# A change to a kernel

A Trainium2 kernel in raw Bass. Each change is traced through the code before it is run; then its result is given, and at the end why.

## The inputs

From the reference program:

~~~python
kernel_name = 'mk_prb_d2_jaxref_r4_0341c4'
~~~

The reference program's inputs, by name, type and shape:

~~~text
L0_attn_hidden_states: float32 [1, 4096, 256]
L0_attn_c_attn_w: float32 [256, 768]
L0_attn_c_attn_b: float32 [768]
L0_attn_c_proj_w: float32 [256, 256]
L0_attn_c_proj_b: float32 [256]
L0_ffn_kernel: bfloat16 [256, 256]
L0_ffn_input_scale: float32 [1]
L0_ffn_kernel_scale: float32 [1]
L0_ffn_bias: bfloat16 [256]
L1_attn_Wqkv: float32 [256, 768]
L1_attn_Wproj: float32 [256, 256]
L1_ffn_n1_w: float32 [256]
L1_ffn_n2_w: float32 [256]
L1_ffn_wq: float32 [256, 256]
L1_ffn_wk: float32 [256, 256]
L1_ffn_wv: float32 [256, 256]
L1_ffn_wo: float32 [256, 256]
L1_ffn_qn_w: float32 [16]
L1_ffn_kn_w: float32 [16]
L1_ffn_gate_w: float32 [4, 256]
L1_ffn_e0_up: float32 [512, 256]
L1_ffn_e0_down: float32 [256, 512]
L1_ffn_e1_w1: float32 [512, 256]
L1_ffn_e1_w2: float32 [512, 256]
L1_ffn_e1_down: float32 [256, 512]
L1_ffn_e2_l1: float32 [512, 256]
L1_ffn_e2_l2: float32 [512, 512]
L1_ffn_e2_l3: float32 [512, 512]
L1_ffn_e2_l4: float32 [256, 512]
L1_ffn_e3_down: float32 [256, 256]
L1_ffn_e3_up: float32 [512, 256]
L1_ffn_e3_out: float32 [256, 512]
~~~

## The kernel

This version passes the check below. Parts that the changes do not touch are left out, as marked.

~~~python
from contextlib import ExitStack
import numpy as np
import concourse.bass as bass
from concourse import mybir
F32 = mybir.dt.float32
BF16 = mybir.dt.bfloat16
F16 = mybir.dt.float16
U32 = mybir.dt.uint32
F32R = mybir.dt.float32r
ALU = mybir.AluOpType
ACT = mybir.ActivationFunctionType
AX = mybir.AxisListType
P = 128
TOKENS, DIM = 4096, 256
HEADS, HEAD_DIM = 16, 16
STRIP = 512
STRIPS = TOKENS // STRIP
BLOCKS = STRIP // P
DC = DIM // P
GROUP = 4
GROUPS = HEADS // GROUP
GCOL = 32
# ... lines 23 to 30 left out
NSTR = TOKENS // STRIDE
# ... lines 32 to 60 left out
def _build(nc, ctx, d, out):
# ... lines 62 to 99 left out
    with ExitStack() as st1:
# ... lines 101 to 177 left out
        def embed_pe():
# ... lines 179 to 189 left out
            for s in range(STRIPS):
                high_low = xt[s % 2]
                pe.wait_ge(xt_split, s + 1)
                for b in range(BLOCKS):
                    tok = slice(b * P, (b + 1) * P)
# ... lines 195 to 280 left out
        def embed_dve():
# ... lines 282 to 350 left out
            for s in range(STRIPS):
                vt = ves[s % 2]
                for half in range(2):
# ... lines 354 to 356 left out
                    for i in range(2):
                        b = 2 * half + i
                        dve.tensor_tensor(
                            vt[:, b, :].rearrange("p (h n) -> p h n", n=GCOL)[:, :, 0:HEAD_DIM],
# ... lines 361 to 377 left out
                    m.then_inc(part_low_set, 1)
                if s + 1 < STRIPS:
                    low(s + 1)
                for half in range(2):
                    y = ys[half]
                    dve.wait_ge(y_copied, 2 * s + half + 1)
                    chain.then(dve.tensor_tensor(y[:], y[:], bias8[:].unsqueeze(1).broadcast_to([P, 2, DIM]), ALU.add))
                    chain.settle()
                    dve.wait_ge(based, s + 1)
                    x_half = xs[s % 3][:, 2 * half:2 * half + 2, :]
                    dve.tensor_tensor(x_half, x_half, y[:], ALU.add).then_inc(summed, 1)
                if s + 1 < STRIPS:
                    quantise(s + 1)
        def embed_pool():
            pool.memset(ones[:], 1.0).then_inc(ones_filled, 1)
            for tile in ves:
                pool.memset(tile[:], 1.0).then_inc(ones_set, 1)
            def base(s):
                pool.wait_ge(normed, s + 1)
                x = xs[s % 3]
                for b in range(BLOCKS):
                    m = pool.tensor_tensor(x[:, b, :], x[:, b, :], bproj[:], ALU.add)
                m.then_inc(based, 1)
            pool.wait_ge(weights_in, 7 * 16)
            base(0)
            for s in range(STRIPS):
                if s + 1 < STRIPS:
                    base(s + 1)
        embed_sp()
        embed_pe()
        embed_act()
        embed_dve()
        embed_pool()
        stage_end([(gemm8_done, 2 * STRIPS), (y_copied, 2 * STRIPS), (summed, 2 * STRIPS), (part_low_set, 2 * STRIPS), (ones_stored, 16),
                   (v_stored[0], 64 * 4), (v_stored[1], 64 * 4), (parts_stored, 32 * STRIPS),
                   (base_stored[0], 16 * 3), (base_stored[1], 16 * 3), (base_stored[2], 16 * 2)])
    queries_in, ao_stored = [sem(f"queries_in{i}") for i in range(8)], [sem(f"aos_stored{i}") for i in range(2)]
    pv_copied, negated = sem("pv_copied"), sem("negated")
    def attend(jobs, stage, splits, past):
        sparse = jobs == (0,)
        held = 4 if sparse else 8
        groups = [(a, g) for a in jobs for g in range(GROUPS)]
        units = [(a, g, j if n % 2 == 0 else STRIPS - 1 - j) for n, (a, g) in enumerate(groups) for j in range(STRIPS)]
        sizes = [NSTR // P + 1 if sparse else BLOCKS * (j + 1) for _, _, j in units]
        ends = list(np.cumsum(sizes).tolist())
        total = ends[-1]
        def tiles_of(n):
            j = units[n][2]
            if sparse:
                return [("strided", 2 * i + odd, b) for i in range(PAIRS) for b in range(BLOCKS) for odd in range(2)] + [
                    ("local", odd, b) for b in range(0, BLOCKS, 2) for odd in range(2)]
            return [(kc, 2 * i + odd, b) for kc in range(j + 1) for i in range(PAIRS) for b in range(BLOCKS) for odd in range(2)]
        def lead(n):
            if sparse:
                return sizes[0] + 2
            if n >= len(units) - STRIPS:
                return sizes[n] + 4
            return min(max(sizes) + 4, 10 + int((2 * BLOCKS * (ends[n] - sizes[n])) ** 0.5))
        order = []
        ahead = [(n, t) for n in range(len(units)) for t in tiles_of(n)]
        at = 0
        def emit_tiles(goal):
            nonlocal at
            while at < min(goal, len(ahead)):
                n, tile = ahead[at]
                first_tile = at == 0 or ahead[at - 1][0] != n
                if first_tile:
                    order.append(("queries", n + 1, None))
                order.append(("tile", n, tile))
                of_unit = at - 4 * (ends[n] - sizes[n])
                if of_unit == 5 and n >= 1:
                    order.append(("hand", n - 1, None))
                at += 1
                if at == 4 * ends[n]:
                    order.append(("negate", n, None))
                    if n == len(units) - 1:
                        order.append(("hand", n, None))
        for n in range(len(units)):
            emit_tiles(4 * (ends[n] - sizes[n] + lead(n)))
            emit_tiles(4 * ends[n] + 6)
# ... lines 458 to 473 stand in the diff
            if kind in ("tile", "hand", "out"):
                side_at[kind, n, what] = len(side_at)
        with ExitStack() as st:
            keys_in, values_in, str_in = ([sem(f"{k}_{stage}_in{i}") for i in range(2)] for k in ("keys", "values", "strided"))
            first_keys_in = sem(f"first_keys_{stage}_in")
            masks_in, bias_set = sem(f"masks_{stage}_in"), sem(f"after_bias_{stage}_set")
            side_filled, side_freed = sem(f"side_filled_{stage}"), sem(f"side_freed_{stage}")
            scored, exp_done, weighed = (sem(f"{k}_{stage}") for k in ("scored", "exp_done", "weighed"))
            split_done = sem(f"split_{stage}")
            compacted = sem("strided_keys_set") if sparse else None
            keys = [sbuf(st, f"keys_{stage}_{i}", [P, PAIRS, TOKENS], F32R) for i in range(2)]
            values = [sbuf(st, f"values_{stage}_{i}", [P, TOKENS // P, GROUP * GCOL]) for i in range(2)]
            queries = [sbuf(st, f"queries_{stage}_{i}", [P, PAIRS, STRIP], F32R) for i in range(held)]
            probs = [sbuf(st, f"probs_{stage}_{i}", [P, 2, STRIP]) for i in range(6)]
            maxes = [sbuf(st, f"maxes_{stage}_{i}", [P, GROUP * BLOCKS, STRIPS]) for i in range(2)]
            neg = sbuf(st, f"neg_{stage}", [P, GROUP * BLOCKS])
            neg_parts = [sbuf(st, f"neg_parts_{stage}_{i}", [P, 2, MROWS, PAIRS, BLOCKS], F32R) for i in range(2)]
            neg_rows = [sbuf(st, f"neg_rows_{stage}_{i}", [MROWS * GROUP * BLOCKS, P], F32R) for i in range(2)]
            outs = [sbuf(st, f"outs_{stage}_{i}", [P, STRIP]) for i in range(2)]
            recips = [sbuf(st, f"recips_{stage}_{i}", [P, BLOCKS, GROUP]) for i in range(2)]
            aos = [sbuf(st, f"aos_{stage}_{i}", [P, BLOCKS, GROUP * HEAD_DIM]) for i in range(2)]
            masks = []
            masked_scores = [sbuf(st, f"masked_scores_{stage}_{i}", [P, STRIP]) for i in range(2)]
            if not sparse:
                causal_add = sbuf(st, "causal_add", [P, STRIP], BF16)
                eye2 = sbuf(st, "eye2_bf", [P, 2, P], BF16)
                tri_key2 = sbuf(st, "tri_key2", [P, 2, P], BF16)
                halves = [(eye2, "c_ident_bf"), (tri_key2, "c_tri_key")]
            if sparse:
                after_add = sbuf(st, "after_add", [P, 2 * NSTR - P // STRIDE], F16)
                str_keys = [sbuf(st, f"str_keys_{i}", [P, PAIRS, NSTR], F32R) for i in range(2)]
                str_values = [sbuf(st, f"str_values_{i}", [P, NSTR // P, GROUP * GCOL]) for i in range(2)]
                mask_q = sbuf(st, "mask_q", [P, P // STRIDE], F16)
                eye2 = sbuf(st, "eye2_h", [P, 2, P], F16)
                mask_k2 = sbuf(st, "mask_k2", [P, 2, 2 * P * STRIDE - STRIP], F16)
                after_bias = sbuf(st, "after_bias", [P, 1])
                tri0_q2 = sbuf(st, "tri0_q2", [P, 2, P], F16)
                tri0_k2 = sbuf(st, "tri0_k2", [P, 2, P], F16)
                masks = [(mask_q, "c_mask_q")]
                halves = [(eye2, "c_ident_h"), (mask_k2, "c_mask_k"), (tri0_q2, "c_tri0_q"), (tri0_k2, "c_tri0_k")]
            mask_loads = len(masks) + 2 * len(halves) + 4
            def load_keys(queue, group, tokens, loaded):
                a, g = groups[group]
                for odd in range(2):
                    for i, (_, part) in enumerate(TERMS):
                        src = parts_d[a][part][DIM + g * GROUP * HEAD_DIM:DIM + (g + 1) * GROUP * HEAD_DIM, tokens]
                        first_row = odd * HALF + i * HEAD_DIM
                        queue.dma_start(keys[group % 2][first_row:first_row + HEAD_DIM, :, tokens].bitcast(F32),
                                        src.rearrange("(h o e) t -> o e h t", o=2, e=HEAD_DIM)[odd]).then_inc(loaded, 16)
            def load_values(queue, group):
                a, g = groups[group]
                queue.dma_start(values[group % 2][:], v_d[a][g].rearrange("(b p) n -> p b n", p=P)).then_inc(values_in[group % 2], 16)
                if sparse:
                    queue.dma_start(str_values[group % 2][:], v_d[a][g].rearrange("(c p e) n -> p c e n", p=P, e=STRIDE)
                                    [:, :, STRIDE - 1, :]).then_inc(str_in[group % 2], 16)
            def attend_sp():
                def load_queries(n):
                    a, g, j = units[n]
                    if n >= held:
                        sp.wait_ge(weighed, ends[n - held])
                    for odd in range(2):
                        for i, (part, _) in enumerate(TERMS):
                            src = parts_d[a][part][g * GROUP * HEAD_DIM:(g + 1) * GROUP * HEAD_DIM, j * STRIP:(j + 1) * STRIP]
                            first_row = odd * HALF + i * HEAD_DIM
                            sp.dma_start(queries[n % held][first_row:first_row + HEAD_DIM, :, :].bitcast(F32),
                                         src.rearrange("(h o e) t -> o e h t", o=2, e=HEAD_DIM)[odd]).then_inc(queries_in[n % 8], 16)
                def load_split(i):
                    tiles, loaded, chunks = splits
                    src, high, _ = chunks[i]
                    if i >= 2:
                        sp.wait_ge(split_done, i - 1)
                    sp.dma_start(tiles[i % 2][:, 0:high.shape[1]], src).then_inc(loaded[i % 2], 16)
                for tile, name in masks:
                    sp.dma_start(tile[:], d[name]).then_inc(masks_in, 16)
                for tile, name in halves:
                    for odd in range(2):
                        sp.dma_start(tile[odd * HALF:(odd + 1) * HALF, :, :], d[name][:, 0:tile.shape[2]].rearrange("(a r) n -> r a n", r=HALF)).then_inc(masks_in, 16)
                for tile in keys:
                    for odd in range(2):
                        first_row = odd * HALF + TROWS
                        sp.dma_start(tile[first_row:first_row + MROWS, :, :].bitcast(F32), ones_d).then_inc(masks_in, 16)
                if sparse:
                    load_keys(sp, 0, slice(0, TOKENS), first_keys_in)
                    load_queries(0)
                else:
                    load_keys(sp, 0, slice(0, STRIP), first_keys_in)
                    load_queries(0)
                for kind, n, what in order:
# ... lines 562 to 565 left out
                    elif kind == "hand":
                        sp.wait_ge(side_freed, side_at[kind, n, what] + 1)
# ... lines 568 to 571 left out
                    elif kind == "out":
                        a, g, j = units[n]
                        sp.wait_ge(side_freed, side_at[kind, n, what] + 1)
                        cols = slice(g * GROUP * HEAD_DIM, (g + 1) * GROUP * HEAD_DIM)
                        sp.dma_start(rows_of(ao_d[a], j)[:, :, cols], aos[n % 2][:]).then_inc(ao_stored[n % 2], 16)
            def wait_keys(n):
                group = n // STRIPS
                if group == 0:
                    pe.wait_ge(first_keys_in, 96)
                    if not sparse and n >= 1:
                        pe.wait_ge(keys_in[0], 96)
                else:
                    pe.wait_ge(keys_in[group % 2], 96 * (group // 2 + (1 if group % 2 or not sparse else 0)))
            def attend_pe():
                def rows(h, n):
                    return slice(h % 2 * HALF, h % 2 * HALF + n)
                def add_masks(banks, mask, start, stop):
                    for part in range(2):
                        for odd, bank in banks:
                            own = slice(odd * HALF, (odd + 1) * HALF)
# ... lines 592 to 595 left out
                    return m
                pe.wait_ge(masks_in, 16 * mask_loads)
                for kind, n, what in order:
                    if kind not in ("tile", "hand", "out", "unit", "score", "weigh"):
                        continue
                    a, g, j = units[n]
                    k, q = keys[n // STRIPS % 2], queries[n % held]
                    v = values[n // STRIPS % 2]
                    if kind in ("tile", "hand", "out"):
                        e = side_at[kind, n, what]
                        bank = psum[:, 5 + e % 3, :]
                        if e >= 3:
                            pe.wait_ge(side_freed, e - 2)
                    if kind == "tile":
                        kc, h, b = what
                        if what == tiles_of(n)[0]:
                            pe.wait_ge(queries_in[n % 8], 128 * ((past + n) // 8) + 96)
                            wait_keys(n)
                            if sparse:
                                pe.wait_ge(compacted, 2 * (n // STRIPS + 1))
                        if kc == "strided":
                            m = pe.matmul(bank, q[rows(h, TROWS), h // 2, b * P:(b + 1) * P], str_keys[n // STRIPS % 2][rows(h, TROWS), h // 2, :],
                                          start=True, stop=True)
                        elif kc == "local":
                            add_masks([(h, bank)], tri0_q2, True, False)
                            for i in range(PAIRS):
                                for block in (b, b + 1):
                                    own, col = j * STRIP + block * P, (2 * i + block - b) * P
                                    m = pe.matmul(bank[:, col:col + P], q[rows(h, TROWS), i, block * P:(block + 1) * P],
                                                  k[rows(h, TROWS), i, own:own + P], start=False, stop=(i == PAIRS - 1 and block > b))
                        else:
                            width = (b + 1) * P if kc == j else STRIP
                            m = pe.matmul(bank[:, 0:width], q[rows(h, TROWS), h // 2, b * P:(b + 1) * P],
                                          k[rows(h, TROWS), h // 2, kc * STRIP:kc * STRIP + width], start=True, stop=True)
                        m.then_inc(side_filled, 1)
                    elif kind == "hand":
                        pe.wait_ge(negated, past + n + 1)
                        pe.transpose(bank[0:MROWS * GROUP * BLOCKS, 0:P], neg_parts[n % 2][:].bitcast(F32).rearrange("p o s h b -> p (o s h b)"),
                                     ident[:]).then_inc(side_filled, 1)
                    elif kind == "out":
                        pe.wait_ge(pv_copied, past + n + 1)
                        for b in range(BLOCKS):
                            m = pe.transpose(bank[:, b * P:(b + 1) * P], outs[n % 2][:, b * P:(b + 1) * P], ident[:])
                        m.then_inc(side_filled, 1)
                    elif kind == "unit":
                        pe.wait_ge(queries_in[n % 8], 128 * ((past + n) // 8 + 1))
                    elif kind == "score":
                        m_at, c, h = what
                        i = 2 * m_at + h // 2
                        at2 = 2 * (i % 2)
                        if h % 2 == 0 and i >= 2:
                            pe.wait_ge(exp_done, i - 1)
                        if h % 2 == 0:
                            continue
                        pair = [psum[:, at2, :], psum[:, at2 + 1, :]]
                        if not sparse:
                            diagonal = c >= BLOCKS * j
                            first_col = max(0, c - BLOCKS * j) * P
                            for odd in range(2):
                                own, full = rows(odd, SROWS), pair[odd]
                                m = pe.matmul(full[:, first_col:STRIP], k[own, h // 2, c * P:(c + 1) * P], q[own, h // 2, first_col:STRIP],
                                              start=True, stop=not diagonal)
                            if diagonal:
                                m = add_masks([(odd, full[:, first_col:first_col + P]) for odd, full in enumerate(pair)], tri_key2, False, True)
                        elif c < NSTR // P:
                            before = j * STRIP - c * P * STRIDE
                            partly = -STRIP < before < P * STRIDE
                            for odd in range(2):
                                own, full = rows(odd, SROWS), pair[odd]
                                m = pe.matmul(full, str_keys[n // STRIPS % 2][own, h // 2, c * P:(c + 1) * P], q[own, h // 2, :],
                                              start=True, stop=not partly)
                            if partly:
                                m = add_masks(list(enumerate(pair)), mask_k2[:, :, before:before + STRIP], False, True)
                        else:
                            add_masks(list(enumerate(pair)), tri0_k2, True, False)
                            for b in range(BLOCKS):
                                at = j * STRIP + b * P
                                for odd, full in enumerate(pair):
                                    own = rows(odd, SROWS)
                                    m = pe.matmul(full[:, b * P:(b + 1) * P], k[own, h // 2, at:at + P], q[own, h // 2, b * P:(b + 1) * P],
# ... lines 676 to 683 stand in the diff
                            if n >= 1:
# ... lines 685 to 703 stand in the diff
                        act.wait_ge(first_keys_in, 96)
                        act.wait_ge(masks_in, 16 * mask_loads)
                    else:
                        act.wait_ge(keys_in[group % 2], 96 * (group // 2 + group % 2))
                    if group >= 2:
                        act.wait_ge(weighed, ends[STRIPS * (group - 1) - 1])
                    for odd in range(2):
                        own = slice(odd * HALF, odd * HALF + SROWS)
                        act.activation(str_keys[group % 2][own, :, :], keys[group % 2][own, :, STRIDE - 1::STRIDE].bitcast(F32),
                                       ACT.Copy).then_inc(compacted, 1)
                if sparse:
                    compact(0)
                    act.wait_ge(bias_set, 1)
                for n, (a, g, j) in enumerate(units):
                    if sparse and n % STRIPS == STRIPS - 3 and n // STRIPS + 1 < len(groups):
                        compact(n // STRIPS + 1)
                    for c in range(sizes[n]):
                        m_at = ends[n] - sizes[n] + c
                        first_col = 0 if sparse else max(0, c - BLOCKS * j) * P
                        hidden = sparse and c < NSTR // P and j * STRIP - c * P * STRIDE <= -STRIP
                        extra = {"bias": after_bias[:, 0:1]} if hidden else {}
                        for half in range(2):
                            i = 2 * m_at + half
                            at2 = 2 * (i % 2)
                            act.wait_ge(scored, i + 1)
                            if i >= 6 and half == 0:
                                act.wait_ge(weighed, m_at - 2)
                            act.activation(probs[i % 6][:, :, first_col:STRIP], psum[:, at2:at2 + 2, first_col:STRIP],
                                           ACT.Exp, scale=SCALE, **extra).then_inc(exp_done, 1)
                    act.wait_ge(weighed, ends[n])
                    if n >= 2:
                        act.wait_ge(side_filled, side_at["out", n - 2, None] + 1)
                    act.activation(outs[n % 2][:], psum[:, 4, :], ACT.Copy).then_inc(pv_copied, 1)
            def attend_dve():
                if sparse:
                    dve.memset(after_bias[:], NEG0 * SCALE).then_inc(bias_set, 1)
                    chain.then(dve.memset(after_add[:, 0:NSTR - P // STRIDE], 0.0))
                    chain.then(dve.memset(after_add[:, NSTR:], NEG0))
                    dve.wait_ge(masks_in, 16 * mask_loads)
                    chain.then(dve.tensor_copy(after_add[:, NSTR - P // STRIDE:NSTR], mask_q[:]))
                else:
                    chain.then(dve.memset(causal_add[:], 0.0))
                    chain.settle()
                    chain.then(dve.tensor_copy(causal_add[:, STRIP - P:STRIP], tri_query[:]))
                chain.settle()
                for kind, n, what in order:
                    if kind == "tile":
                        kc, h, b = what
                        a, g, j = units[n]
                        e = side_at[kind, n, what]
                        bank, mx = psum[:, 5 + e % 3, :], maxes[n % 2]
                        dve.wait_ge(side_filled, e + 1)
                        if kc in ("strided", j):
                            width, mask = STRIP, None
                            if kc == "strided":
                                first = (STRIPS * BLOCKS - 1 - BLOCKS * j - b) * P // STRIDE
                                mask = after_add[:, first:first + NSTR]
                            else:
                                width = (b + 1) * P
                                mask = causal_add[:, STRIP - width:STRIP]
                            if e >= 2:
                                dve.wait_ge(side_freed, e - 1)
                            m = dve.tensor_tensor_reduce(out=masked_scores[e % 2][:, 0:width], in0=bank[:, 0:width], in1=mask, scale=1.0, scalar=-3e38,
                                                         op0=ALU.add, op1=ALU.max,
                                                         accum_out=mx[:, h * BLOCKS + b, 0:1] if sparse else mx[:, h * BLOCKS + b, kc:kc + 1])
                        elif kc == "local":
                            m = dve.tensor_reduce(mx[:].rearrange("p (h o b) s -> p o h b s", o=2, b=BLOCKS)[:, h, :, b:b + 2, 1],
                                                  bank.rearrange("p (h b n) -> p h b n", h=PAIRS, b=2), AX.X, ALU.max)
                        else:
                            m = dve.tensor_reduce(mx[:, h * BLOCKS + b, kc:kc + 1], bank, AX.X, ALU.max)
                        m.then_inc(side_freed, 1)
                    elif kind == "negate":
                        a, g, j = units[n]
                        mx, n3 = maxes[n % 2], neg_parts[n % 2]
                        dve.wait_ge(side_freed, side_at["tile", n, tiles_of(n)[-1]] + 1)
                        if n >= 2:
                            dve.wait_ge(side_filled, side_at["hand", n - 2, None] + 1)
                        high = n3[:, :, 0].rearrange("p o h b -> p h o b")
                        low = n3[:, :, 1].rearrange("p o h b -> p h o b")
                        negs = neg[:].rearrange("p (h o b) -> p h o b", o=2, b=BLOCKS)
                        chain.then(dve.tensor_reduce(neg[:], mx[:, :, 0:2 if sparse else j + 1], AX.X, ALU.max, negate=True))
# ... lines 785 to 788 left out
                    elif kind == "hand":
                        e = side_at[kind, n, what]
# ... lines 791 to 794 left out
                    elif kind == "out":
                        e = side_at[kind, n, what]
# ... lines 797 to 805 left out
            def attend_pool():
                tiles, loaded, chunks = splits
                def load(group):
                    if group == 1:
                        pool.wait_ge(weighed, ends[0])
                    else:
                        pool.wait_ge(weighed, ends[STRIPS * (group - 1) - 1])
                    load_keys(pool, group, slice(0, TOKENS), keys_in[group % 2])
                    load_values(pool, group)
                if not sparse:
                    load_keys(pool, 0, slice(STRIP, TOKENS), keys_in[0])
# ... lines 817 to 831 left out
            stage_end([(side_freed, len(side_at)), (side_filled, len(side_at)), (weighed, total), (pv_copied, past + len(units)),
# ... lines 833 to 836 left out
    attend((0,), "sparse", (stage3, [sem(f"stage3_in{i}") for i in range(2)], [
# ... lines 838 to 840 left out
    with middle_early, ExitStack() as st3:
# ... lines 842 to 882 left out
        parts_order.append((STRIPS - 1, 2))
# ... lines 884 to 897 left out
        for s in range(STRIPS):
            if s + 1 < STRIPS:
                root_order += [("ln", s + 1), ("rms", s + 1)]
            if s >= 1:
                root_order.append(("heads", s - 1))
        root_order.append(("heads", STRIPS - 1))
# ... lines 904 to 948 left out
        def middle_pe():
# ... lines 950 to 984 left out
            def project(s, a, weight):
                xt = xts[a - 1]
                pe.wait_ge(x_split, 2 * s + a)
                for b in range(BLOCKS):
                    tok = slice(b * P, (b + 1) * P)
# ... lines 990 to 1109 left out
        def middle_dve():
# ... lines 1111 to 1191 left out
            def make_lows(s, a):
# ... lines 1193 to 1196 left out
                for half in range(2):
                    dve.wait_ge(part_high_set, 2 * k + half + 1)
                    fs = slice(2 * half, 2 * half + 2)
# ... lines 1200 to 1280 left out
    with ExitStack() as st5:
# ... lines 1282 to 1308 left out
        for name, n_in, n_out, first_col in (
                ("e0_down", HID, DIM, MASKED), ("e2_l2", HID, HID, 0), ("e1_down", HID, DIM, MASKED), ("e3_down", DIM, DIM, 0),
                ("e2_l3", HID, HID, 0), ("e3_up", DIM, HID, 0), ("e2_l4", HID, DIM, MASKED), ("e3_out", HID, DIM, MASKED)):
            late_chunks += matrix(st5, name, d["L1_ffn_" + name], n_in, n_out, first_col)
# ... lines 1313 to 1318 left out
        for name, _, _, n_out, _, gate in layers:
            first_h.append(first_h[-1] + n_out * (2 if gate else 1))
            first_g.append(first_g[-1] + n_out)
# ... lines 1322 to 1326 left out
        for s in range(STRIPS):
# ... lines 1328 to 1331 left out
            if s + 1 < STRIPS:
                o_order.append(("router", s + 1, 0))
# ... lines 1334 to 1718 left out
~~~

## The check

Each version is built for the chip and then run in the instruction-level simulator with its race detector on. The run must end, and the outputs must be finite and agree with the reference within bounds. A version can fail by a data race, a semaphore race, a deadlock, NaN or inf, wrong values, a read of memory that it has not written, or a refusal by the build. The simulator fills memory that was never written with NaN and refuses most reads of bytes that still belong to an earlier tile.

## Change 1, to the kernel above

~~~diff
--- before.py
+++ after.py
@@ -458,16 +458,16 @@
             order.append(("unit", n, None))
             for c in range(sizes[n]):
                 m = ends[n] - sizes[n] + c
-                emit_tiles(4 * (m + lead(n)) + 2)
                 for h in range(GROUP):
                     order.append(("score", n, (m, c, h)))
-                    if n >= 1 and c == 1 and h == 3:
-                        order.append(("out", n - 1, None))
-                    if h % 2 == 1:
-                        emit_tiles(4 * (m + lead(n)) + (2, 4)[h // 2])
-                if c >= 1:
-                    order.append(("weigh", n, (m - 1, c - 1)))
-            order.append(("weigh", n, (m, c)))
+                if n >= 1 and c == 1:
+                    order.append(("out", n - 1, None))
+                for half in range(2):
+                    emit_tiles(4 * (m + lead(n)) + 2 * half + 2)
+                    if c >= 1:
+                        order.append(("weigh", n, (m - 1, c - 1, half)))
+            order.append(("weigh", n, (m, c, 0)))
+            order.append(("weigh", n, (m, c, 1)))
         order.append(("out", len(units) - 1, None))
         side_at = {}
         for kind, n, what in order:
@@ -676,8 +676,8 @@
                                                   start=False, stop=(b == BLOCKS - 1))
                         m.then_inc(scored, 1)
                     else:
-                        m_at, c = what
-                        if c == 0:
+                        m_at, c, half = what
+                        if c == 0 and half == 1:
                             pe.wait_ge(values_in[n // STRIPS % 2], 16 * (n // STRIPS // 2 + 1))
                             if sparse:
                                 pe.wait_ge(str_in[n // STRIPS % 2], 16 * (n // STRIPS // 2 + 1))
@@ -685,19 +685,24 @@
                                 pe.wait_ge(pv_copied, past + n)
                         pe.wait_ge(exp_done, 2 * m_at + 2)
                         local = sparse and c == NSTR // P
-                        for b in (range(BLOCKS) if local else (None,)):
+                        first_col = max(half * STRIP // 2 if c else 0, 0 if sparse else (c - BLOCKS * j) * P)
+                        last_col = (half + 1) * STRIP // 2 if c else half * STRIP
+                        if first_col >= last_col:
+                            continue
+                        for b in (range(first_col // P, last_col // P) if local else (None,)):
                             for h in range(GROUP):
                                 own_rows = slice(h * GCOL, (h + 1) * GCOL)
                                 if local:
                                     cols, vt = slice(b * P, (b + 1) * P), v[:, BLOCKS * j + b, own_rows]
                                 elif sparse:
-                                    cols, vt = slice(0, STRIP), str_values[n // STRIPS % 2][:, c, own_rows]
+                                    cols, vt = slice(first_col, last_col), str_values[n // STRIPS % 2][:, c, own_rows]
                                 else:
-                                    cols, vt = slice(max(0, c - BLOCKS * j) * P, STRIP), v[:, c, own_rows]
+                                    cols, vt = slice(first_col, last_col), v[:, c, own_rows]
                                 m = pe.matmul(psum[own_rows, 4, cols], vt, probs[(2 * m_at + h // 2) % 6][:, h % 2, cols],
                                               start=(c == 0), stop=(c == sizes[n] - 1 and b in (None, BLOCKS - 1)),
                                               skip_group_check=True)
-                        m.then_inc(weighed, 1)
+                        if half == 1:
+                            m.then_inc(weighed, 1)
             def attend_act():
                 def compact(group):
                     if group == 0:
~~~

### Trace

1. The diff, hunk by hunk.
 - Order list: the `emit_tiles(4 * (m + lead(n)) + 2)` before the scores goes. All four score entries come first, then `("out", n - 1)` at `c == 1`. Then come `emit +2`, weigh half 0, `emit +4`, weigh half 1. The unit's last chunk gets two entries. This touches the indices in `side_at`, hence banks 5 to 7 and `masked_scores[e % 2]`.
 - Weigh unpacking: a third field `half`. The waits on `values_in`, `str_in` and `pv_copied` run only at `c == 0 and half == 1`.
 - Weigh body: column bounds `first_col` and `last_col`, a `continue` on an empty range, and split column slices in PSUM bank 4 and `probs`. `weighed` is incremented only at `half == 1`.

2. Column ranges, dense, j = 0, sizes 4.
 - c = 0: half 0 gives first 0, last 0, so `continue`. Half 1 gives 0..512.
 - c = 1: half 0 gives max(0, 128) = 128..256, half 1 gives 256..512.
 - c = 2: half 0 gives 256..256, skipped; half 1 gives 256..512.
 - c = 3: half 0 gives 384 >= 256, skipped; half 1 gives 384..512.
 - The old slices were 0.., 128.., 256.. and 384..512, so each union is the same. For j = 3, c = 5, the bound (5-12)*128 is negative and the halves are 0..256 and 256..512. The last trip, c = 15, gives 384..512. No column is doubled or lost.

3. Sparse ranges. The strided score fills a 512-wide bank with `str_keys[..., :]`, and `after_add[:, first:first + NSTR]` is matched with `width = STRIP`, so NSTR = 512 and sizes are 5. For c = 1..3 the halves are 0..256 and 256..512. The local chunk c = 4 has `range(0, 2)`, then `range(2, 4)`, so blocks 0, 1, 2, 3 come once each, with `v[:, BLOCKS * j + b, ...]` unchanged.

4. Do the PSUM flags survive the split? `start=(c == 0)` now runs only in half 1 of c = 0, over all 512 columns of quadrant h (`own_rows` is 32 rows). If half 0 of c = 0 had run with start as well, the second start would have cleared the bits of the first, since the Trainium skill's PSUM page says that such a matmul clears the whole bank on the quadrants it writes. The empty range prevents that. Each h has its own quadrant, so four starts do not clear each other. All later matmuls use `start=False` on columns whose bits c = 0 set, and therefore add. `stop` at the last chunk: dense half 0 is skipped at c = 4j+3; sparse half 0 has b in {0, 1}, so stop falls on b = 3 as before.

5. Is `m` the right instruction for `m.then_inc(weighed, 1)`? Half 1 is never empty: its largest first_col is 384. `m` is then the last h = 3 matmul of the half. One increment per chunk leaves `(weighed, total)` right. Half 0 matmuls are issued earlier, and the Trainium skill's tensor engine page states that matmuls start and end in program order, so the increment covers both halves.

6. Reads of `probs`. Both halves meet `pe.wait_ge(exp_done, 2 * m_at + 2)` before any matmul. ACT writes columns from `max(0, c - BLOCKS * j) * P`; c = 4j+1 writes from 128 and half 0 reads from 128, so no unwritten byte is read. Overwrite of `probs[i % 6]`: at m_at = 3, ACT waits for `weighed` >= 1, which is chunk 0 with both halves ended. At m_at = 10 it waits for 8, which covers chunk 7. Slots 20 % 6 = 2 and 14 % 6 = 2 belong to chunks 10 and 7, so the wait fits.

7. Bank 4 between units. ACT copies after `weighed` >= `ends[n]`. The first write of unit n+1 is c = 0, half 1, which waits for `pv_copied`; c = 0, half 0 writes nothing. Values are likewise first read in half 1, after their wait. Could half 0 of c = 1 come earlier? It stands one position later in the same PE queue. Closed.

8. Score/exp cycle. Score m, h = 2, waits for `exp_done` >= 2m, so for both exps of chunk m-1. These need `weighed` >= m-3. The PE has by then issued half 1 of chunk m-2. At m = 5: exps of chunk 4 need weighed 2, and chunks 0..3 are issued. No cycle.

9. Does the later emission starve anything? The score needs the hand of its own unit. By the `unit` entry, after `emit_tiles(4 * ends[n] + 6)`, tile index 4*ends[n]+5 is in the order, the one with `of_unit == 5` that appends `hand n`; for the last unit the hand follows its last tile. These calls precede the chunk loop and are unchanged. After the loop body the goals equal the old ones.

10. Do the tiles wait on something not yet issued? A tile of unit n needs its queries, loaded after `weighed` >= `ends[n - held]`. In sparse, lead is 7: the first tile of unit 8 is index 160, reached at m = 33 (goal 162), inside unit 6. Queries for 8 need `ends[4]` and the `queries` 9 entry needs `ends[5]` = 30; weigh entries through chunk 31 are already issued there. Compact for group 1 sits before unit 5 on ACT. At both new emit points the number of finished weigh chunks in the PE order is the old one (for c >= 1, m-2 is the last), so no load wait is newly unmet.
 - Dense, at unit 15 the lead of 36 reaches into unit 19; `queries` 20 needs `ends[12]`, long past.

11. `out` moves two tiles earlier. It waits for `pv_copied` >= past + n; ACT makes that copy after the last weigh of unit n-1, issued before unit n, and before the exps of unit n. The scores of c = 1 ahead of it are the same ones as before. It needs `side_freed` >= e-2, which DVE gives by walking the same `order`. ACT's copy of unit n waits for out n-2, placed in unit n-1 at c = 1. The smallest size is 4, so c = 1 always exists. No cycle.

12. Changed side indices. PE bank `5 + e % 3`, DVE `masked_scores[e % 2]` and its wait `side_freed` >= e-1 all come from one `side_at`. With e = 7, bank 6 was last used by entry 4 and the wait is for 5 frees, so entry 4 is done. The slot 7 % 2 was last used by entry 5 or earlier, and the wait for 6 frees covers it. A shift in e changes no distance. Entry count is unchanged for `stage_end`.

13. Other readers of the changed tuple. DVE handles tile, negate, hand and out; printed SP branches handle hand and out. SP lines 562 to 565 and pool lines 817 to 831 are left out, and nothing printed there unpacks a weigh entry. The DVE bodies of hand and out are left out too.

14. Operand legality: outputs are at most 512 fp32 columns in one bank, output partitions start at 0/32/64/96, and moving and output widths match (`cols` is used for both). `first_col` in the PE function is assigned afresh in each branch before use.

15. Weighing. No fault was found. The riskiest new access is the partial accumulation into bank 4 by half 0; it is closed by `last_col = (half + 1) * STRIP // 2 if c else half * STRIP`, which keeps one full-width start, and by the increment only in half 1. The forecast is a pass.

Verdict before the run: it passes the check (chance of passing: 93 in 100).

### Result

The version passed the check. It also gave the right result on a Trainium2 chip.

## Why change 1 passed

A near version produced NaN or inf:

~~~text
NonfiniteError: recips_dense_0 has 640 nonfinite elements, 1.953125%
~~~

From that version to this one:

~~~diff
--- before.py
+++ after.py
@@ -678,5 +678,5 @@
                     else:
                         m_at, c, half = what
-                        if c == 0 and half == 0:
+                        if c == 0 and half == 1:
                             pe.wait_ge(values_in[n // STRIPS % 2], 16 * (n // STRIPS // 2 + 1))
                             if sparse:
@@ -686,6 +686,6 @@
                         pe.wait_ge(exp_done, 2 * m_at + 2)
                         local = sparse and c == NSTR // P
-                        first_col = max(half * STRIP // 2, 0 if sparse else (c - BLOCKS * j) * P)
-                        last_col = (half + 1) * STRIP // 2
+                        first_col = max(half * STRIP // 2 if c else 0, 0 if sparse else (c - BLOCKS * j) * P)
+                        last_col = (half + 1) * STRIP // 2 if c else half * STRIP
                         if first_col >= last_col:
                             continue
~~~

The weak place is the opening of the accumulation in PSUM bank 4. All halves share `start=(c == 0)`. The line `last_col = (half + 1) * STRIP // 2 if c else half * STRIP` gives half 0 of chunk 0 an empty range, which `continue` skips. Half 1 then starts columns 0 to 512 once per head.

The near version used 0..256 and 256..512 for chunk 0, both with start set. The Trainium skill's PSUM page gives the deciding rule: a starting matmul clears the written bits of the whole 2 KiB bank on the quadrants it writes, not only its own columns. The second start therefore cleared the bits of columns 0..255. The first later matmul there, with `start=False`, overwrote chunk 0's sum instead of adding to it.

In dense strip 0, chunk 1 does this to columns 128..255; in later strips it covers 0..255. The lost part includes chunk 0's share of the ones columns, presumably the softmax denominator.

The message names only `recips_dense_0`. Likely the remaining exponentials of some rows underflowed to a zero sum whose reciprocal is not finite. The lines that form the reciprocals are left out, and the message does not name the matmul pair.

The trace in hindsight. The forecast was right. Step 4 decided it: it states the bank-wide clear, imagines half 0 of chunk 0 running with start, and closes on the empty range. The near version is that case.

Step 7 has one false statement: "It stands one position later in the same PE queue". Half 0 of chunk 1 follows half 1 of chunk 0 only after the four score entries of the next trip, and any tiles emitted there. Its order conclusion holds.

Step 3's NSTR = 512 is inferred from printed shapes, since `STRIDE` is not printed. Step 13 leaves some bodies unseen. The pass leaves no sign of a fault in them for this run.

To carry over. When a matmul that opens a PSUM accumulation is split by columns, check that only one start is issued per bank and 32-partition quadrant before the accumulation ends, because a second start makes later matmuls overwrite the first part.
